# A change to a kernel

A Trainium2 kernel in raw Bass. Each change is traced through the code before it is run; then its result is given, and at the end why.

## The kernel

This version passes the check below. Parts that the changes do not touch are left out, as marked.

~~~python
from contextlib import ExitStack
import concourse.bass as bass
from concourse import mybir
F32 = mybir.dt.float32
F32R = mybir.dt.float32r
U32 = mybir.dt.uint32
ALU = mybir.AluOpType
ACT = mybir.ActivationFunctionType
AX = mybir.AxisListType
P = 128
B, S, D = 16, 100, 256
NTOK = B * S
SC = 361
H = 16
DC = D // P
# ... lines 16 to 22 left out
E = 8
HID0, HID1 = 1024, 256
HC0, HC1 = HID0 // P, HID1 // P
TC = 400
NTC = NTOK // TC
BPC = TC // S
LN_EPS = 1e-5
# ... lines 30 to 40 left out
def wait(eng, sem, value):
    if isinstance(value, int) and value <= 0:
        return
    eng.wait_ge(sem, value)
# ... lines 45 to 48 left out
    for sem, value in waits:
# ... lines 50 to 56 left out
def allocate_persistent(nc, ctx, t):
    def sb(name, shape, dt=F32):
        return ctx.enter_context(nc.sbuf_tensor(name, shape, dt))
    t.x = sb("x_rows", [S, B, D])
    t.xT = [sb(f"xnormT_{k}", [P, DC, NTOK], F32R) for k in ("hi", "lo")]
    t.ident = sb("identity", [P, P])
# ... lines 63 to 66 left out
    t.tanh_g = sb("tanh_g", [S, 4])
    t.minus_half = sb("minus_half", [S, B])
    t.mv0 = sb("mean_var0", [S, B, 2])
    t.rstd0 = sb("rstd0", [S, B])
    t.xn = sb("xnorm_rows", [S, D])
def prepare(nc, t, dram, inputs):
    with ExitStack() as ctx:
        def sem(name):
            return ctx.enter_context(nc.semaphore(name))
# ... lines 76 to 79 left out
        turned, high_ready, low_ready = sem("pre_turned"), sem("pre_high"), sem("pre_low")
        stats_ready, ident_ready = sem("pre_stats_ready"), sem("pre_ident_ready")
        weights_low, q_low = sem("pre_weights_low"), sem("pre_q_low")
        stats = ctx.enter_context(nc.sbuf_tensor("pre_stats", [S, B, 6], F32))
        var_eps = ctx.enter_context(nc.sbuf_tensor("pre_var_eps", [S, B], F32))
        xn = [ctx.enter_context(nc.sbuf_tensor(f"pre_xn{k}", [S, D], F32)) for k in range(4)]
        ps = [ctx.enter_context(nc.psum_tensor(f"pre_ps{k}", [P, DC, S], F32)) for k in range(4)]
# ... lines 87 to 90 left out
        def _(sp):
# ... lines 92 to 100 left out
            sp.wait_ge(inputs.rows_in, 64)
        @block.gpsimd
        def _(pool):
            pool.memset(t.ident[:], 0.0).then_inc(pool_own, 1)
            pool.memset(t.minus_half[:], -0.5).then_inc(pool_own, 1)
# ... lines 106 to 120 left out
        def _(act):
            act.wait_ge(g_in, 32)
            act.activation(t.tanh_g[:], t.gate_rows[:], ACT.Tanh).then_inc(act_own, 1)
# ... lines 124 to 131 left out
            for b in range(B):
# ... lines 133 to 136 left out
                act.wait_ge(turned, b + 1)
                act.copy(t.xT[0][:, :, b * S:(b + 1) * S], ps[b % 4][:]).then_inc(high_ready, 1)
        @block.vector
        def _(dve):
            for k in range(2):
                dve.wait_ge(x_in[k], 16)
                for b in range(k * HALF, (k + 1) * HALF):
                    dve.bn_stats(stats[:, b, :], t.x[:, b, :]).then_inc(dve_own, 1)
# ... lines 145 to 148 left out
            for b in range(B + 2):
# ... lines 150 to 152 left out
                if b < B:
                    if b >= 4:
                        dve.wait_ge(turned, b - 3)
                    dve.tensor_scalar(xn[b % 4][:], t.x[:, b, :], t.mv0[:, b, 0:1], t.rstd0[:, b:b + 1],
                                      ALU.subtract, ALU.mult).then_inc(xn_ready, 1)
                if b >= 2:
                    c = b - 2
                    dve.wait_ge(high_ready, c + 1)
                    cols = slice(c * S, (c + 1) * S)
                    dve.tensor_tensor(t.xT[1][:, :, cols], ps[c % 4][:], t.xT[0][:, :, cols].bitcast(F32),
                                      ALU.subtract).then_inc(low_ready, 1)
            inputs.split_low(dve, "q", q_low)
        @block.tensor
        def _(pe):
            pe.wait_ge(ident_ready, 1)
            for b in range(B):
# ... lines 169 to 173 left out
                ins.then_inc(turned, 1)
LAG_T, LAG_V = 2, 3
RING = 3
PAIRS = B // 2
class Job:
    def __init__(self, part, kind, batch, args, step):
        self.part, self.kind, self.batch, self.args, self.step = part, kind, batch, args, step
# ... lines 181 to 217 left out
    if odd and h in (1, 3):
# ... lines 219 to 222 left out
class Plan:
    def __init__(self, side_jobs, prologue, act_kinds, dve_kinds):
        self.kinds = {"act": act_kinds, "dve": dve_kinds}
        self.jobs, count = [], {"all": 0, "act": 0, "dve": 0}
        for part in PARTS:
            if part == "last":
                for key in count:
                    count[key] += (PAIRS - 3) * self.per[key]
            before = dict(count)
            for where, (kind, batch, args) in self._listed(part, side_jobs, prologue):
                job = Job(part, kind, batch, args, where)
                job.n, job.n_act, job.n_dve = count["all"], count["act"], count["dve"]
                count["all"] += 1
                count["act"] += kind in act_kinds
                count["dve"] += kind in dve_kinds
                self.jobs.append(job)
            if part == "middle":
                self.per = {key: count[key] - before[key] for key in count}
                assert self.per["all"] % RING == 0
# ... lines 242 to 258 left out
    def before(self, job, far=RING):
# ... lines 260 to 268 left out
class AttentionInputs:
    def __init__(self, nc, ctx, t, dram, layer):
        L0 = layer == 0
        n = f"a{layer}_"
        nch = CH0 if L0 else DC
        width = nch * P
        def sb(name, shape, dt=F32):
            return ctx.enter_context(nc.sbuf_tensor(n + name, shape, dt))
        def parts(name, shape):
            return [sb(f"{name}_{k}", shape, F32R) for k in ("hi", "lo")]
        def sem(name):
            return ctx.enter_context(nc.semaphore(n + name))
        self.nc, self.t, self.dram, self.n = nc, t, dram, n
        self.L0, self.nch, self.width, self.pre = L0, nch, width, f"L{layer}_xattn_"
        self.wq, self.wk, self.wv = (parts(w, [P, DC, width]) for w in ("wq", "wk", "wv"))
        self.wo = parts("wo", [P, nch, D])
        self.ctx_raw = sb("ctx_raw", [P, DC, SC])
        self.cT = [parts(f"ctxT{k}", [P, DC, CW]) for k in range(2)]
        self.bv_rows, self.bo_rows = sb("bv_rows", [S, width]), sb("bo_rows", [S, D])
        if L0:
            self.gamma, self.beta = sb("gamma_rows", [S, D]), sb("beta_rows", [S, D])
        self.w_in = {k: sem(f"w{k}_loaded") for k in "kqvo"}
        self.w_high, self.rows_in = sem("weights_high"), sem("rows_loaded")
        self.ctx_in, self.ctx_high, self.ctx_low = sem("ctx_loaded"), sem("ctx_high"), sem("ctx_low")
        self.scale = {"k": 1.0, "q": DK0 ** -0.5 if L0 else -(DK1 ** -0.5), "v": 1.0, "o": 1.0}
        self.parts = {"k": self.wk, "q": self.wq, "v": self.wv, "o": self.wo}
# ... lines 295 to 297 left out
    def load(self, sp):
# ... lines 299 to 305 left out
        sp.dma_start(self.bo_rows[:], self.dram[self.pre + "bo"].to_broadcast([S, D])).then_inc(self.rows_in, 16)
# ... lines 307 to 311 left out
    def split_context_high(self, act):
        act.wait_ge(self.ctx_in, 16)
        act.copy(self.cT[0][0][:, :, 0:SC], self.ctx_raw[:]).then_inc(self.ctx_high, 1)
    def split_context_low(self, pool):
        pool.wait_ge(self.ctx_high, 1)
        pool.tensor_tensor(self.cT[0][1][:, :, 0:SC], self.ctx_raw[:], self.cT[0][0][:, :, 0:SC].bitcast(F32),
                           ALU.subtract).then_inc(self.ctx_low, 1)
# ... lines 319 to 331 left out
def attention(nc, t, dram, layer, inputs):
# ... lines 333 to 349 left out
    with ExitStack() as ctx:
        def sb(name, shape, dt=F32):
            return ctx.enter_context(nc.sbuf_tensor(n + name, shape, dt))
        def ps(name):
            return ctx.enter_context(nc.psum_tensor(n + name, [P, 512], F32))
        def parts(name, shape):
            return [sb(f"{name}_{k}", shape, F32R) for k in ("hi", "lo")]
        def sem(name):
            return ctx.enter_context(nc.semaphore(n + name))
# ... lines 359 to 370 left out
        stats = sb("bn_stats", [S, 2, 6])
        mv = sb("mean_var", [S, 2, 2])
        var_eps = sb("var_eps", [S, 2])
        rstd = sb("rstd", [S, 2])
# ... lines 375 to 396 left out
        turned, av = sem("probs_turned"), sem("values_done")
# ... lines 398 to 423 left out
        def steps(name):
            if name == "prologue":
                return []
            return [(local, h) for local in range(1 if name == "tail" else 2) for h in range(H)]
# ... lines 428 to 441 left out
        def _(sp):
            def load_context(b):
                wait(sp, ctx_high, b)
                wait(sp, ctx_low, b)
# ... lines 446 to 448 left out
            def load_mask(b, k):
                wait(sp, mask_ready, b - 1)
# ... lines 451 to 462 left out
        def _(pe):
            def job(name, pair, j):
                b = 2 * pair + j.batch
                bank, old = r_ps[j.n % RING], plan.before(j)
# ... lines 467 to 483 left out
                elif j.kind == "Q":
                    c, half = j.args
                    m = 2 * S if half is None else S
                    cols = xcols(b + (half or 0), m)
# ... lines 488 to 509 left out
            def scores_of(name, pair, local, h):
# ... lines 511 to 519 left out
                wait(pe, exped if L0 else neg_max, g - 1)
# ... lines 521 to 528 left out
            def turn(name, pair, local, h):
# ... lines 530 to 536 left out
                ins.then_inc(turned, 1)
            def values(name, pair, local, h):
                pe.wait_ge(*copied_at(pair, local, h))
                if h % hpo == 0:
                    wait(pe, o_scaled, o_per * (2 * pair + local) + h // hpo)
# ... lines 542 to 565 left out
        def _(pool):
# ... lines 567 to 582 left out
            if L0:
                pool.tensor_scalar(gamma[:], gamma[:], t.tanh_g[:, 0:1], None, ALU.mult).then_inc(scaled, 1)
                pool.tensor_scalar(beta[:], beta[:], t.tanh_g[:, 0:1], None, ALU.mult).then_inc(scaled, 1)
                pool.wait_ge(scaled, 2)
            base = 0 if L0 else 3
            def split_low(b, k):
                pool.wait_ge(ctx_high, b + 1)
                pool.tensor_tensor(cT[k][1][:, :, 0:SC], ctx_raw[:], cT[k][0][:, :, 0:SC].bitcast(F32),
                                   ALU.subtract).then_inc(ctx_low, 1)
            def inverse_root(k, stats_sem, out_sem, b, links):
                wait_apart(pool, (stats_sem, b + 1))
                pool.tensor_scalar(var_eps[:, k:k + 1], mv[:, k, 1:2], LN_EPS, None, ALU.add).then_inc(pool_chain, 1)
                pool.wait_ge(pool_chain, links + 1)
                pool.tensor_tensor(rstd[:, k:k + 1], var_eps[:, k:k + 1], t.minus_half[:, 0:1],
                                   ALU.pow).then_inc(out_sem, 1)
            def add_bv(pair, local, half):
                cols = slice(half * 512, half * 512 + 512) if L0 else slice(0, width)
                pool.wait_ge(o_scaled, o_per * (2 * pair + local) + half + 1)
                pool.tensor_tensor(o_rows[:, cols], o_rows[:, cols], bv_rows[:, cols], ALU.add).then_inc(o_biased, 1)
            def mask_queries(pair, local):
                for c in range(nch):
                    pool.wait_ge(q_parts, nch * pair + c + 1)
                    wait(pool, scores, G(pair, local, 0) - H)
# ... lines 606 to 612 left out
            def enlarge_mask(b, k, loads):
                wait_apart(pool, (mask_in[k], 16 * loads), (neg_max, H * (b - 1)))
                pool.tensor_scalar(mask_big[k][:], mask_rows[k][:], 1e9, None, ALU.mult).then_inc(mask_ready, 1)
            def part(name, pair):
# ... lines 617 to 623 left out
                for local, h in steps(name):
# ... lines 625 to 628 left out
                    if L0 and h == 6 and p is not None:
                        pool.wait_ge(base_norm, p + 1)
                        pool.tensor_tensor(xn_bo[:], xn_bo[:], bo_rows[:], ALU.add).then_inc(base_ready, 1)
# ... lines 632 to 635 left out
                    if L0 and h == 11 and p is not None:
                        pool.wait_ge(z_ready, p + 1)
                        pool.tensor_tensor(z[:], z[:], gamma[:], ALU.mult).then_inc(pool_chain, 1)
                        pool.wait_ge(pool_chain, base + 4 * p + 2)
                        pool.tensor_tensor(z[:], z[:], beta[:], ALU.add).then_inc(pool_chain, 1)
                        pool.wait_ge(pool_chain, base + 4 * p + 3)
                        pool.tensor_tensor(brow(p), brow(p), z[:], ALU.add).then_inc(x_ready, 1)
# ... lines 643 to 655 left out
        def _(act):
            biases = {"K": t.bias[:, slice(*span(f"bk{layer}"))], "Q": t.bq0s if L0 else t.bq1s}
            def split_high(b, k):
# ... lines 659 to 661 left out
                act.copy(cT[k][0][:, :, 0:SC], ctx_raw[:]).then_inc(ctx_high, 1)
            def probabilities(name, pair, local, h):
                g = G(pair, local, h)
                act.wait_ge(neg_max, g + 1)
                wait(act, turned, g - 3)
# ... lines 667 to 673 left out
            def copy_turned(pair, local, h):
                g = G(pair, local, h)
                act.wait_ge(turned, g + 1)
                wait(act, av, g - 3)
                act.copy(pT[h % 4][:], t_ps[h % 2][0:KR, 0:KT * S].rearrange("k (t s) -> k t s", s=S))\
                   .then_inc(copied[1], 1)
            def read(name, pair, j):
# ... lines 681 to 683 left out
                bank = r_ps[j.n % RING]
# ... lines 685 to 689 left out
                elif j.kind == "Q":
# ... lines 691 to 693 left out
                    if not L0:
                        wait(act, q_parts, nch * (pair + int(j.batch == 2) - 1) + c + 1)
# ... lines 696 to 726 left out
        def _(dve):
# ... lines 728 to 732 left out
            def maximum(name, pair, local, h):
                g = G(pair, local, h)
                if L0:
                    dve.wait_ge(scores, g + 1)
                    wait(dve, exped, g - 3)
# ... lines 738 to 745 left out
            def copy_turned(pair, local, h):
                g = G(pair, local, h)
                dve.wait_ge(turned, g + 1)
                wait(dve, av, g - 3)
                dve.tensor_copy(pT[h % 4][:], t_ps[h % 2][0:KR, 0:KT * S].rearrange("k (t s) -> k t s", s=S))\
                   .then_inc(copied[0], 1)
            def scale_o(pair, local, half):
                m, b = hpo, 2 * pair + local
                dve.wait_ge(av, H * b + hpo * (half + 1))
                wait(dve, o_scaled, o_per * b + half)
# ... lines 756 to 760 left out
                dve.tensor_tensor(to, o[:, :, 0:dv], row_inv[:, 0:m, None].to_broadcast([S, m, dv]),
                                  ALU.mult).then_inc(o_scaled, 1)
            def read(name, pair, j):
                b = 2 * pair + j.batch
                bank = r_ps[j.n % RING]
                if j.kind == "Q" and not L0:
# ... lines 767 to 769 left out
                    wait(dve, q_masked, 2 * nch * (pair + int(j.batch == 2)))
                    dve.tensor_copy(q_part[0][:, c, :], q_flat[:, c, :]).then_inc(q_high, 1)
                    dve.wait_ge(q_high, k + 1)
                    dve.tensor_tensor(q_part[1][:, c, :], q_flat[:, c, :], q_part[0][:, c, :].bitcast(F32),
                                      ALU.subtract).then_inc(q_parts, 1)
# ... lines 775 to 800 left out
                elif j.kind == "OP":
# ... lines 802 to 806 left out
                    if not L0:
                        dve.scalar_tensor_tensor(out=brow(b), in0=y[:], scalar=t.tanh_g[:, 1:2], in1=brow(b),
                                                 op0=ALU.mult, op1=ALU.add).then_inc(x_ready, 1)
# ... lines 810 to 815 left out
            def mean_var(k, rows, b, at, out):
                link(dve.bn_stats(stats[:, k, :], rows), b, at)
                dve.bn_aggr(mv[:, k, :], stats[:, k, :]).then_inc(out, 1)
            def part(name, pair):
# ... lines 820 to 823 left out
                for local, h in steps(name):
# ... lines 825 to 832 left out
                    if p is not None:
# ... lines 834 to 848 left out
                        if h == 13:
                            dve.wait_ge(x_rstd, p + 1)
                            dve.tensor_scalar(t.xn[:], brow(p), mv[:, 1, 0:1], rstd[:, 1:2],
                                              ALU.subtract, ALU.mult).then_inc(xn_ready, 1)
# ... lines 853 to 855 left out
class Router:
    LAST = 8
    def __init__(self, nc, ctx, t, dram, layer, banks):
        def sb(name, shape, dt=F32):
            return ctx.enter_context(nc.sbuf_tensor(n + name, shape, dt))
        def sem(name):
            return ctx.enter_context(nc.semaphore(n + name))
        n = f"r{layer}_"
        self.t, self.dram, self.layer, self.banks = t, dram, layer, banks
        self.nr = nr = NR if layer == 0 else E
        self.w_raw = sb("w_raw", [P, DC, nr])
        self.w = [sb(f"w_{k}", [P, DC, nr], F32R) for k in ("hi", "lo")]
        self.bias = sb("bias_rows", [S, nr])
        self.logitT = sb("logitT", [nr, NTOK])
        self.logit = sb("logit", [S, B, nr])
        self.prob = sb("prob", [S, B, E])
        self.lang = sb("lang", [S, B, 4])
        self.mix = sb("mix", [S, B, 4])
        self.one = sb("one_per_token", [S, B])
        self.inv = sb("inverse", [S, B])
        self.top = sb("top8", [S, B, E])
        self.index = sb("index", [S, B, E], U32)
        self.index_f = sb("index_f", [S, B, 2])
        self.iota = sb("iota", [S, E])
        self.hit = [sb(f"hit{k}", [S, B, E]) for k in range(2)]
        self.gates = sb("gates", [S, B, E])
        self.w_in, self.w_split, self.chain = sem("w_loaded"), sem("w_split"), sem("dve_chain")
        self.logits_done, self.logits_read, self.logit_turned = (
            sem("logits_done"), sem("logits_read"), sem("logit_turned"))
        self.ask_exp, self.exp_done = sem("ask_exp"), sem("exp_done")
        self.gates_ready, self.gates_turned, self.gatesT_ready, self.gates_out = (
            sem("gates_ready"), sem("gates_turned"), sem("gatesT_ready"), sem("gates_stored"))
        self.links = 0
# ... lines 889 to 894 left out
    def store_gates(self, sp):
        sp.wait_ge(self.gatesT_ready, NTC)
# ... lines 897 to 907 left out
    def turn_logits(self, pe):
        pe.wait_ge(self.logits_read, NTC)
# ... lines 910 to 949 left out
    def softmax_start(self, dve, to, x, m):
        self.link(dve, dve.tensor_reduce(self.one[:], x, AX.X, ALU.max))
        dve.tensor_tensor(to, x, self.per_token(self.one, m), ALU.subtract).then_inc(self.ask_exp, 1)
# ... lines 953 to 960 left out
    def stage(self, dve, k):
        L0, logit, mix, lang, prob, top = self.layer == 0, self.logit, self.mix, self.lang, self.prob, self.top
        turned = self.banks[0][0:S, 0:B * self.nr].rearrange("s (b e) -> s b e", e=self.nr)
# ... lines 964 to 971 left out
        if L0 and k == 1:
            self.softmax_end(dve, lang[:], 4, 0)
            self.link(dve, dve.tensor_tensor(mix[:, :, 0:3], lang[:, :, 0:3], lang[:, :, 1:4], ALU.add))
            self.link(dve, dve.tensor_copy(mix[:, :, 3:4], lang[:, :, 3:4]))
        if k == 2:
            if L0:
                for e in range(0, E, 4):
                    ins = dve.scalar_tensor_tensor(out=logit[:, :, e:e + 4], in0=mix[:], scalar=0.1,
                                                   in1=logit[:, :, e:e + 4], op0=ALU.mult, op1=ALU.add)
                self.link(dve, ins)
            self.softmax_start(dve, prob[:], logit[:, :, 0:E], E)
        if k == 3:
            self.softmax_end(dve, prob[:], E, 1 if L0 else 0)
# ... lines 985 to 992 left out
        if k == 6:
            dve.tensor_copy(self.index_f[:], self.index[:, :, 0:2])
            self.link(dve, dve.tensor_tensor(self.one[:], top[:, :, 0], top[:, :, 1], ALU.add))
            if not L0:
                self.link(dve, dve.tensor_scalar(self.one[:], self.one[:], 1e-20, None, ALU.add))
            self.link(dve, dve.reciprocal(self.inv[:], self.one[:]))
        if k == 7:
            dve.tensor_tensor(top[:, :, 0:2], top[:, :, 0:2], self.per_token(self.inv, 2), ALU.mult)
            for i in range(2):
                ins = dve.tensor_tensor(self.hit[i][:], self.iota[:, None, :].to_broadcast([S, B, E]),
                                        self.per_token(self.index_f[:, :, i], E), ALU.is_equal)
            self.link(dve, ins)
        if k == 8:
            for i in range(2):
                ins = dve.tensor_tensor(self.hit[i][:], self.hit[i][:], self.per_token(top[:, :, i], E), ALU.mult)
# ... lines 1008 to 1014 stand in the diff
        def sb(name, shape, dt=F32):
            return ctx.enter_context(nc.sbuf_tensor(n + name, shape, dt))
        def ps(name):
            return ctx.enter_context(nc.psum_tensor(n + name, [P, 512], F32))
        def sem(name):
            return ctx.enter_context(nc.semaphore(n + name))
        w1 = [[sb(f"w1_{k}{p}", [P, DC, HID0], F32R) for p in ("hi", "lo")] for k in range(2)]
        w2 = [[sb(f"w2_{k}{p}", [P, HC0, D], F32R) for p in ("hi", "lo")] for k in range(2)]
        raw = [sb(f"w_raw{k}", [P, 1024]) for k in range(4)]
        b2 = sb("b2_rows", [E, D])
        gate = [sb(f"gate{k}", [P, NTOK]) for k in range(2)]
        h = [sb(f"hidden{k}", [P, TC]) for k in range(4)]
        h_parts = [[sb(f"hidden{k}{p}", [P, TC], F32R) for p in ("hi", "lo")] for k in range(4)]
        gated = [sb(f"gated{k}", [P, TC]) for k in range(DC)]
        h_ps = [ps(f"ps_hidden{k}") for k in range(2)]
        spare = [ps(f"ps_spare{k}") for k in range(2)]
        y_ps = [[ps(f"ps_y{k}{d}") for d in range(DC)] for k in range(2)]
        raw_in = [sem(f"raw_in{k}") for k in range(4)]
        w_high, w_low, b2_in = sem("w_high"), sem("w_low"), sem("b2_loaded")
        gate_in = [sem(f"gate_loaded{k}") for k in range(2)]
        init_done, init_read = sem("init_done"), sem("init_read")
        hidden, activated, high, split = sem("hidden_done"), sem("activated"), sem("hidden_high"), sem("hidden_split")
# ... lines 1037 to 1046 stand in the diff
                part("middle", i)
            part("last", E // 2 - 1)
            part("tail", E // 2)
        def steps(name):
            return [(e, c, k) for e in range(2) for c in range(NTC) for k in range(HC0)]
        def step_no(pair, e, c, k):
            return 2 * STEPS * pair + STEPS * e + HC0 * c + k
        @block.sync
        def _(sp):
            def load(e, k):
                wait(sp, w_low, 4 * e + k - 3)
                e_ = slice(e, e + 1) if isinstance(e, int) else bass.ds(e, 1)
# ... lines 1059 to 1061 left out
                else:
                    rows = slice((k - 2) * 4 * P, (k - 1) * 4 * P)
                    sp.dma_start(raw[k][:].rearrange("p (c d) -> p c d", d=D),
                                 dram["L0_ffn_w2"][e_, rows, :].rearrange("a (c p) d -> p (a c) d", p=P))\
                        .then_inc(raw_in[k], 16)
            def load_gate(e, slot):
                wait(sp, y_read, NTC * (e - 1))
# ... lines 1069 to 1079 left out
            with sp.Fori(1, E // 2) as i:
# ... lines 1081 to 1086 left out
        def raw_piece(k):
            return raw[k][:] if k < 2 else raw[k][:].rearrange("p (c d) -> p c d", d=D)
        @block.gpsimd
        def _(pool):
            def low(e, slot, k):
                pool.wait_ge(w_high, 4 * e + k + 1)
                to = w_piece(slot, k)
                pool.tensor_tensor(to[1], raw_piece(k), to[0].bitcast(F32), ALU.subtract).then_inc(w_low, 1)
            def add_up(name, pair, e, c):
                m = NTC * (2 * pair + e) + c
                if name == "first" and m < NTC:
                    pool.wait_ge(init_read, DC * (m + 1))
                for d in range(DC):
                    pool.wait_ge(y_read, m + 1)
                    acc = t.accT[:, d, c * TC:(c + 1) * TC]
                    ins = pool.tensor_tensor(acc, acc, gated[d][:], ALU.add)
                ins.then_inc(summed, 1)
            for k in range(4):
                low(0, 0, k)
            def part(name, pair):
                for e, c in ((e, c) for e in range(2) for c in range(NTC)):
                    if name == "tail":
                        if (e, c) == (0, 0):
                            add_up(name, pair, -1, NTC - 1)
                        continue
                    if not (name == "first" and e == 0 and c == 0):
# ... lines 1113 to 1118 stand in the diff
            def high_of(e, slot, k):
                act.wait_ge(raw_in[k], 16 * (e + 1))
                wait(act, y_done, STEPS * (e - 1))
                act.copy(w_piece(slot, k)[0], raw_piece(k)).then_inc(w_high, 1)
# ... lines 1123 to 1129 stand in the diff
                    b = t.bias[:, at:at + 1] if isinstance(at, int) else t.bias[:, bass.ds(at, 1)]
                    act.activation(h[k % 4][:], h_ps[k % 2][:, 0:TC], ACT.Gelu, bias=b).then_inc(activated, 1)
                    if k == 5 and not (name == "last" and e == 1):
                        high_of(2 * pair + e + 1, 1 - e, c)
                    if name == "first" and s in EXP_AT:
                        router.exponents(act, EXP_AT[s])
                    if name == "first" and s - 1 in INIT_AT:
                        c = INIT_AT[s - 1]
                        act.wait_ge(init_done, c + 1)
                        for d in range(DC):
                            ins = act.copy(t.accT[:, d, c * TC:(c + 1) * TC], spare[d][:, 0:TC])
                            ins.then_inc(init_read, 1)
            walk(act, part)
        @block.vector
# ... lines 1144 to 1149 stand in the diff
                dve.wait_ge(gate_in[e % 2], 16 * (pair + 1 + e // 2))
                wait(dve, summed, m)
                for d in range(DC):
                    ins = dve.tensor_tensor(gated[d][:], y_ps[c % 2][d][:, 0:TC],
                                            gate[e % 2][:, c * TC:(c + 1) * TC], ALU.mult)
                ins.then_inc(y_read, 1)
# ... lines 1156 to 1162 stand in the diff
                    if name == "first" and s in COPY_AT:
                        router.copy_gates(dve, COPY_AT[s])
                    dve.wait_ge(activated, s + 1)
                    wait(dve, y_done, s - 3)
                    dve.tensor_copy(h_parts[k % 4][0][:], h[k % 4][:]).then_inc(high, 1)
                    dve.wait_ge(high, s + 1)
                    dve.tensor_tensor(h_parts[k % 4][1][:], h[k % 4][:], h_parts[k % 4][0][:].bitcast(F32),
                                      ALU.subtract).then_inc(split, 1)
                    if k == 2 and not (name == "first" and e == 0 and c <= 1):
                        read_y(pair, e if c else e - 1, (c - 1) % NTC)
                    if name == "first" and (e, c, k) == (0, 2, 0):
# ... lines 1174 to 1179 stand in the diff
            router.logits(pe)
            router.turn_logits(pe)
            def start_sums(c):
                if c == 0:
                    pe.wait_ge(b2_in, 16)
                    pe.wait_ge(router.gatesT_ready, NTC)
                wait(pe, init_read, DC * c)
                for d in range(DC):
                    ins = pe.matmul(spare[d][:, 0:TC], b2[:, d * P:(d + 1) * P],
                                    t.gatesT[:, c * TC:(c + 1) * TC], start=True, stop=True)
                ins.then_inc(init_done, 1)
            def hidden_of(pair, e, c, k):
# ... lines 1192 to 1194 left out
                wait(pe, activated, s - 1)
                for d in range(DC):
                    ins = three_pass(pe, h_ps[k % 2][:, 0:TC], [x[:, d, k * P:(k + 1) * P] for x in w1[e]],
                                     [x[:, d, c * TC:(c + 1) * TC] for x in t.xT], d == 0, d == DC - 1)
                ins.then_inc(hidden, 1)
            def output_of(pair, e, c, k):
                s = step_no(pair, e, c, k)
                m = NTC * (2 * pair + e) + c
                pe.wait_ge(split, s + 1)
                if k == 0:
                    wait(pe, y_read, m - 1)
                for d in range(DC):
                    ins = three_pass(pe, y_ps[c % 2][d][:, 0:TC], [x[:, k, d * P:(d + 1) * P] for x in w2[e % 2]],
                                     [x[:] for x in h_parts[k % 4]], k == 0, k == HC0 - 1)
                ins.then_inc(y_done, 1)
            def part(name, pair):
                for e, c, k in steps(name):
# ... lines 1212 to 1217 stand in the diff
                    output_of(pair, back // STEPS, back % STEPS // HC0, back % HC0)
                    if name == "first" and s in TURN_AT:
                        router.turn_gates(pe, TURN_AT[s])
# ... lines 1221 to 1241 stand in the diff
        @block.sync
        def _(sp):
            inputs.load(sp)
# ... lines 1245 to 1303 stand in the diff
        @block.scalar
        def _(act):
# ... lines 1306 to 1314 stand in the diff
    W = DC * HID1 + HC1 * D
    n = "e1_"
    with ExitStack() as ctx:
        def sb(name, shape, dt=F32):
            return ctx.enter_context(nc.sbuf_tensor(n + name, shape, dt))
        def ps(name):
            return ctx.enter_context(nc.psum_tensor(n + name, [P, 512], F32))
        def sem(name):
            return ctx.enter_context(nc.semaphore(n + name))
        w = [sb(f"w_{p}", [P, NE, W], F32R) for p in ("hi", "lo")]
        raw = [sb(f"w_raw{k}", [P, W]) for k in range(2)]
        b2 = sb("b2_rows", [E, D])
        gate = [sb(f"gate{k}", [P, E, TC]) for k in range(2)]
# ... lines 1328 to 1332 left out
        y_ps = [[ps(f"ps_y{k}{d}") for d in range(DC)] for k in range(2)]
# ... lines 1334 to 1337 left out
        hidden, activated, gated, high, split = (
            sem("hidden_done"), sem("activated"), sem("gated"), sem("hidden_high"), sem("hidden_split"))
        y_done, y_read, turned, x_done, stored = (
            sem("y_done"), sem("y_read"), sem("turned"), sem("x_done"), sem("stored"))
        router = Router(nc, ctx, t, dram, 1, h_ps)
        with nc.Block() as block:
            @block.sync
            def _(sp):
                def load(e):
# ... lines 1347 to 1349 left out
                    a = dram["L1_ffn_up_w"][e] if e < E else dram["L1_ffn_sh_up_w"]
# ... lines 1351 to 1361 left out
            def _(pool):
                for e in range(NE):
                    pool.wait_ge(w_high, e + 1)
                    pool.tensor_tensor(w[1][:, e, :], raw[e % 2][:], w[0][:, e, :].bitcast(F32),
                                       ALU.subtract).then_inc(w_low, 1)
            @block.scalar
            def _(act):
                def high_of(e):
                    act.wait_ge(raw_in[e % 2], 32 * (e // 2 + 1))
                    act.copy(w[0][:, e, :], raw[e % 2][:]).then_inc(w_high, 1)
# ... lines 1372 to 1397 left out
        steps = [(e, k) for e in range(NE) for k in range(HC1)]
        @block.sync
        def _(sp):
            def load_gates(c):
                wait(sp, gated, E * HC1 * (c - 1))
# ... lines 1403 to 1406 left out
            for b in range(B):
                sp.wait_ge(x_done, b + 1)
# ... lines 1409 to 1411 left out
        def _(act):
            def read_y(c):
                act.wait_ge(y_done, STEPS * (c + 1))
                wait(act, turned, BPC * c)
# ... lines 1416 to 1420 left out
            def part(name, c):
                for e, k in steps if name != "tail" else ():
                    s = STEPS * c + HC1 * e + k
                    act.wait_ge(hidden, s + 1)
                    wait(act, split, s - 2)
# ... lines 1426 to 1434 left out
        def _(dve):
            def finish(b):
                dve.wait_ge(turned, b + 1)
                dve.scalar_tensor_tensor(out=t.x[:, b, :], in0=o_ps[0:S, 0:D], scalar=t.tanh_g[:, 3:4],
                                         in1=t.x[:, b, :], op0=ALU.mult, op1=ALU.add).then_inc(x_done, 1)
            def part(name, c):
                for e, k in steps if name != "tail" else ():
                    s = STEPS * c + HC1 * e + k
                    dve.wait_ge(activated, s + 1)
                    wait(dve, y_done, s - 2)
                    src = h[s % 3]
                    if e < E:
# ... lines 1447 to 1449 left out
                        dve.tensor_tensor(src[:], h[s % 3][:], gate[c % 2][:, e, :], ALU.mult).then_inc(gated, 1)
                        dve.wait_ge(gated, E * HC1 * c + HC1 * e + k + 1)
                    dve.tensor_copy(h_parts[s % 3][0][:], src[:]).then_inc(high, 1)
                    dve.wait_ge(high, s + 1)
                    dve.tensor_tensor(h_parts[s % 3][1][:], src[:], h_parts[s % 3][0][:].bitcast(F32),
                                      ALU.subtract).then_inc(split, 1)
# ... lines 1456 to 1462 left out
        def _(pe):
            pe.wait_ge(b2_in, 16)
            def hidden_of(c, e, k):
                s = STEPS * c + HC1 * e + k
                wait(pe, activated, s - 2)
# ... lines 1468 to 1471 left out
            def output_of(c, e, k):
                s = STEPS * c + HC1 * e + k
                if e == 0 and k == 0:
                    wait(pe, y_read, c - 1)
                    for d in range(DC):
                        pe.matmul(y_ps[c % 2][d][:, 0:TC], b2[:, d * P:(d + 1) * P],
                                  t.gatesT[:, c * TC:(c + 1) * TC], start=True, stop=False)
                pe.wait_ge(split, s + 1)
                for d in range(DC):
                    ins = three_pass(pe, y_ps[c % 2][d][:, 0:TC], [x[:, e, k, d * P:(d + 1) * P] for x in down],
                                     [x[:] for x in h_parts[s % 3]], False, (e, k) == (NE - 1, HC1 - 1))
                ins.then_inc(y_done, 1)
            def turn(b):
                c, j = b // BPC, b % BPC
                pe.wait_ge(y_read, c + 1)
                wait(pe, x_done, b)
                for d in range(DC):
                    ins = pe.transpose(o_ps[0:S, d * P:(d + 1) * P], yT[:, d, j * S:(j + 1) * S], t.ident[:])
                ins.then_inc(turned, 1)
            def part(name, c):
                for e, k in steps:
                    at = HC1 * e + k
                    if name != "tail":
                        hidden_of(c, e, k)
                    back = at - LAG_Y
                    if not (name == "first" and back < 0 or name == "tail" and back >= 0):
                        output_of(c + back // STEPS, back % STEPS // HC1, back % HC1)
                    if name not in ("first", "tail") and at in OUT_STEPS:
                        turn(BPC * (c - 1) + OUT_STEPS.index(at))
                if name == "tail":
                    for j in range(BPC):
                        turn(BPC * (c - 1) + j)
            walk(pe, part)
def flamingo_layers(nc, dram, out):
    t = Core()
    with ExitStack() as persistent:
        allocate_persistent(nc, persistent, t)
        with ExitStack() as ctx:
            inputs = AttentionInputs(nc, ctx, t, dram, 0)
            prepare(nc, t, dram, inputs)
# ... lines 1512 to 1522 stand in the diff
            experts1(nc, t, dram, out)
_PLAIN = ["x", "g_xattn", "g_ffn"] + [f"L{l}_xattn_W{k}" for l in range(2) for k in "qkvo"] + [
    "L0_ffn_w1", "L0_ffn_w2", "L0_ffn_b2", "L1_ffn_up_w", "L1_ffn_down_w", "L1_ffn_down_b",
    "L1_ffn_sh_up_w", "L1_ffn_sh_down_w"]
_ROWS = ["L0_xattn_bv", "L0_xattn_bo", "L0_xattn_ln_gamma", "L0_xattn_ln_beta", "L1_xattn_bv", "L1_xattn_bo"]
def kernel(**inputs):
    import numpy as _np
    import concourse.bacc as _bacc
    from concourse import mybir as _mybir
    from concourse.bass_utils import run_bass_kernel_spmd as _run
    a = {k: _np.asarray(v) for k, v in inputs.items()}
# ... lines 1534 to 1545 left out
    arrays, dram = {}, {}
    for name, v in sent.items():
        v = _np.ascontiguousarray(v)
        arrays[f"in_{name}_dram"] = v
        dram[name] = nc.dram_tensor(f"in_{name}_dram", v.shape, _mybir.dt.from_np(v.dtype), kind="ExternalInput").ap()
    dram["gates"] = nc.dram_tensor("gates_scratch", (E, NTOK), _mybir.dt.float32, kind="Internal").ap()
    out = nc.dram_tensor("out_0_dram", (B, S, D), _mybir.dt.float32, kind="ExternalOutput").ap()
# ... lines 1553 to 1555 left out
~~~

## The check

Each version is built for the chip and then run in the instruction-level simulator with its race detector on. The run must end, and the outputs must be finite and agree with the reference within bounds. A version can fail by a data race, a semaphore race, a deadlock, NaN or inf, wrong values, a read of memory that it has not written, or a refusal by the build. The simulator fills memory that was never written with NaN and refuses most reads of bytes that still belong to an earlier tile. The race detector takes semaphore waits and drains, with what follows from them, as order. Queue order serves between TensorE's matmuls and transposes, except in the row-tile case below; on another engine it does not order a compute instruction's write after an earlier compute instruction's read, whatever the distance. It also counts as data races, when nothing orders them, two engines on one PSUM bank and 32-partition quadrant, reads included; two matmuls from different row tiles of one tiling mode into one bank and quadrant; and two Pool instructions in which different Q7 cores both read or both write the same 16 partitions, the cores being counted from each operand's start partition. A wait on an engine's compute instruction covers its earlier compute instructions. Most reads of SBUF or PSUM bytes last written under another tensor's name are refused, padding included.

## Change 1, to the kernel above

~~~diff
--- before.py
+++ after.py
@@ -1008,7 +1008,7 @@
             self.link(dve, ins)
             dve.tensor_tensor(self.gates[:], self.hit[0][:], self.hit[1][:], ALU.add).then_inc(self.gates_ready, 1)
 LAG_Y = 2
-def experts0(nc, t, dram):
+def experts0(nc, t, dram, closing):
     STEPS = NTC * HC0
     n = "e0_"
     with ExitStack() as ctx:
@@ -1037,10 +1037,18 @@
         y_done, y_read, summed = sem("y_done"), sem("y_read"), sem("summed")
         router = Router(nc, ctx, t, dram, 0, spare)
         block = ctx.enter_context(nc.Block())
+        closing.use(spare[0:1], spare[1:2])
         STAGE_AT = {0: 0, 2: 1, 3: 2, 5: 3, 6: 4, 7: 5, 8: 6, 9: 7, 10: 8}
         EXP_AT = {1: 0, 4: 1}
         TURN_AT, COPY_AT = {11: (0, 1), 12: (2, 3)}, {12: (0, 1), 13: (2, 3)}
         INIT_AT = {14 + c: c for c in range(NTC)}
+        def closed_at(name, s, k):
+            if name == "last" and s >= STEPS or name == "tail":
+                s += 2 * STEPS if name == "tail" else 0
+                b, odd = divmod(s - STEPS - 12 - k, 2)
+                if odd == 0 and 0 <= b < N_CLOSED:
+                    return b
+            return None
         def walk(eng, part):
             part("first", 0)
             with eng.Fori(1, E // 2 - 1) as i:
@@ -1113,6 +1121,14 @@
                         add_up(name, pair, e if c else e - 1, (c - 1) % NTC)
                     if not (name == "last" and e == 1):
                         low(2 * pair + e + 1, 1 - e, c)
+                        continue
+                    for k in range(HC0):
+                        if (b := closed_at(name, STEPS + HC0 * c + k, 1)) is not None:
+                            closing.root(pool, b)
+                if name == "tail":
+                    for s in range(HC0):
+                        if (b := closed_at(name, s, 1)) is not None:
+                            closing.root(pool, b)
             walk(pool, part)
         @block.scalar
         def _(act):
@@ -1123,7 +1139,11 @@
             for k in range(4):
                 high_of(0, 0, k)
             def part(name, pair):
-                for e, c, k in steps(name) if name != "tail" else ():
+                for e, c, k in steps(name):
+                    if (b := closed_at(name, STEPS * e + HC0 * c + k, 4)) is not None:
+                        closing.high(act, b)
+                    if name == "tail":
+                        continue
                     s = step_no(pair, e, c, k)
                     wait_apart(act, (hidden, s + 1), (split, s - 3))
                     at = (2 * pair + e) * HC0 + k
@@ -1144,6 +1164,13 @@
         def _(dve):
             router.split_weights(dve)
             router.copy_logits(dve)
+            def close(name, s):
+                if (b := closed_at(name, s, 4)) is not None:
+                    closing.low(dve, b)
+                if (b := closed_at(name, s, 2)) is not None:
+                    closing.norm(dve, b)
+                if (b := closed_at(name, s, 1)) is not None:
+                    closing.add_to_x(dve, b)
             def read_y(pair, e, c):
                 m = NTC * (2 * pair + e) + c
                 dve.wait_ge(y_done, HC0 * (m + 1))
@@ -1156,7 +1183,8 @@
             def part(name, pair):
                 for e, c, k in steps(name):
                     if name == "tail":
-                        if (e, c, k) == (0, 0, 0):
+                        close(name, STEPS * e + HC0 * c + k)
+                        if (e, c, k) == (0, 0, 1):
                             read_y(pair, -1, NTC - 1)
                         continue
                     s = step_no(pair, e, c, k)
@@ -1174,6 +1202,7 @@
                         read_y(pair, 0, 0)
                     if name == "first" and s in STAGE_AT:
                         router.stage(dve, STAGE_AT[s])
+                    close(name, STEPS * e + HC0 * c + k)
             walk(dve, part)
         @block.tensor
         def _(pe):
@@ -1212,6 +1241,11 @@
                     s = STEPS * e + HC0 * c + k
                     if name != "tail":
                         hidden_of(pair, e, c, k)
+                    if (b := closed_at(name, s, 0)) is not None:
+                        pe.wait_ge(summed, NTC * (E - 1) + b // BPC + 1)
+                        closing.turn_y(pe, b)
+                    if (b := closed_at(name, s, 3)) is not None:
+                        closing.turn_x(pe, b)
                     back = STEPS * e + HC0 * c + k - LAG_Y
                     if name == "first" and back < 0 or name == "tail" and back >= 0:
                         continue
@@ -1221,21 +1255,80 @@
                     if name == "first" and s in INIT_AT:
                         start_sums(INIT_AT[s])
             walk(pe, part)
-def close_layer0(nc, t, inputs):
+class Closing:
+    def __init__(self, nc, ctx, t):
+        n = "c_"
+        def sb(name, shape):
+            return ctx.enter_context(nc.sbuf_tensor(n + name, shape, F32))
+        def sem(name):
+            return ctx.enter_context(nc.semaphore(n + name))
+        self.t = t
+        self.stats = [sb(f"stats{k}", [S, 6]) for k in range(2)]
+        self.mv = [sb(f"mean_var{k}", [S, 2]) for k in range(4)]
+        self.var_eps, self.rstd = sb("var_eps", [S, 4]), sb("rstd", [S, 4])
+        self.xn = [sb(f"xnorm{k}", [S, D]) for k in range(2)]
+        self.y_turned, self.x_done, self.stats_done = sem("y_turned"), sem("x_done"), sem("stats_done")
+        self.mv_done, self.eps_done, self.root_done = sem("mv_done"), sem("eps_done"), sem("root_done")
+        self.xn_done, self.x_turned, self.high_done, self.low_done = (
+            sem("xn_done"), sem("x_turned"), sem("high_done"), sem("low_done"))
+    def use(self, y_banks, x_banks):
+        self.y_banks, self.x_banks = y_banks, x_banks
+    def turn_y(self, pe, i):
+        m = len(self.y_banks)
+        wait(pe, self.x_done, i - m + 1)
+        for d in range(DC):
+            ins = pe.transpose(self.y_banks[i % m][0:S, d * P:(d + 1) * P],
+                               self.t.accT[:, d, i * S:(i + 1) * S], self.t.ident[:])
+        ins.then_inc(self.y_turned, 1)
+    def add_to_x(self, dve, i):
+        t = self.t
+        dve.wait_ge(self.y_turned, i + 1)
+        dve.scalar_tensor_tensor(out=t.x[:, i, :], in0=self.y_banks[i % len(self.y_banks)][0:S, 0:D],
+                                 scalar=t.tanh_g[:, 2:3], in1=t.x[:, i, :],
+                                 op0=ALU.mult, op1=ALU.add).then_inc(self.x_done, 1)
+        dve.wait_ge(self.x_done, i + 1)
+        dve.bn_stats(self.stats[i % 2][:], t.x[:, i, :]).then_inc(self.stats_done, 1)
+        dve.wait_ge(self.stats_done, i + 1)
+        wait(dve, self.xn_done, i - 3)
+        dve.bn_aggr(self.mv[i % 4][:], self.stats[i % 2][:]).then_inc(self.mv_done, 1)
+    def root(self, pool, i):
+        k = i % 4
+        pool.wait_ge(self.mv_done, i + 1)
+        pool.tensor_scalar(self.var_eps[:, k:k + 1], self.mv[k][:, 1:2], LN_EPS, None, ALU.add)\
+            .then_inc(self.eps_done, 1)
+        pool.wait_ge(self.eps_done, i + 1)
+        pool.tensor_tensor(self.rstd[:, k:k + 1], self.var_eps[:, k:k + 1], self.t.minus_half[:, 0:1],
+                           ALU.pow).then_inc(self.root_done, 1)
+    def norm(self, dve, i):
+        dve.wait_ge(self.root_done, i + 1)
+        wait(dve, self.x_turned, i - 1)
+        dve.tensor_scalar(self.xn[i % 2][:], self.t.x[:, i, :], self.mv[i % 4][:, 0:1],
+                          self.rstd[:, i % 4:i % 4 + 1], ALU.subtract, ALU.mult).then_inc(self.xn_done, 1)
+    def turn_x(self, pe, i):
+        m = len(self.x_banks)
+        pe.wait_ge(self.xn_done, i + 1)
+        wait(pe, self.low_done, i - m + 1)
+        for d in range(DC):
+            ins = pe.transpose(self.x_banks[i % m][:, d * S:(d + 1) * S], self.xn[i % 2][:, d * P:(d + 1) * P],
+                               self.t.ident[0:S, 0:S])
+        ins.then_inc(self.x_turned, 1)
+    def turned(self, i):
+        bank = self.x_banks[i % len(self.x_banks)]
+        return bank[:, 0:DC * S].rearrange("p (c s) -> p c s", s=S)
+    def high(self, act, i):
+        act.wait_ge(self.x_turned, i + 1)
+        act.copy(self.t.xT[0][:, :, i * S:(i + 1) * S], self.turned(i)).then_inc(self.high_done, 1)
+    def low(self, dve, i):
+        cols = slice(i * S, (i + 1) * S)
+        dve.wait_ge(self.high_done, i + 1)
+        dve.tensor_tensor(self.t.xT[1][:, :, cols], self.turned(i), self.t.xT[0][:, :, cols].bitcast(F32),
+                          ALU.subtract).then_inc(self.low_done, 1)
+N_CLOSED = 10
+def close_layer0(nc, t, closing, inputs):
     with ExitStack() as ctx:
-        def sem(name):
-            return ctx.enter_context(nc.semaphore("c_" + name))
-        stats = [ctx.enter_context(nc.sbuf_tensor(f"c_stats{k}", [S, 6], F32)) for k in range(2)]
-        mv = [ctx.enter_context(nc.sbuf_tensor(f"c_mv{k}", [S, 2], F32)) for k in range(4)]
-        var_eps = ctx.enter_context(nc.sbuf_tensor("c_var_eps", [S, 4], F32))
-        rstd = ctx.enter_context(nc.sbuf_tensor("c_rstd", [S, 4], F32))
-        xn = [ctx.enter_context(nc.sbuf_tensor(f"c_xn{k}", [S, D], F32)) for k in range(2)]
-        y_ps = [ctx.enter_context(nc.psum_tensor(f"c_ps_y{k}", [S, D], F32)) for k in range(3)]
-        x_ps = [ctx.enter_context(nc.psum_tensor(f"c_ps_x{k}", [P, DC, S], F32)) for k in range(3)]
-        y_turned, x_done, stats_done = sem("y_turned"), sem("x_done"), sem("stats_done")
-        mv_done, eps_done, root_done, xn_done = sem("mv_done"), sem("eps_done"), sem("root_done"), sem("xn_done")
-        x_turned, high_done, low_done = sem("x_turned"), sem("high_done"), sem("low_done")
-        weights_low, q_low = sem("weights_low"), sem("q_low")
+        banks = [ctx.enter_context(nc.psum_tensor(f"c_ps{k}", [P, 512], F32)) for k in range(6)]
+        closing.use(banks[0:3], banks[3:6])
+        weights_low, q_low = (ctx.enter_context(nc.semaphore(k)) for k in ("c_weights_low", "c_q_low"))
         inputs.stage(ctx)
         block = ctx.enter_context(nc.Block())
         L2, L3 = 2, 3
@@ -1245,59 +1338,25 @@
             sp.wait_ge(inputs.rows_in, 32)
         @block.tensor
         def _(pe):
-            for b in range(B + L2):
+            for b in range(N_CLOSED, B + L2):
                 if b < B:
-                    if b >= 3:
-                        pe.wait_ge(x_done, b - 2)
-                    for d in range(DC):
-                        ins = pe.transpose(y_ps[b % 3][:, d * P:(d + 1) * P], t.accT[:, d, b * S:(b + 1) * S],
-                                           t.ident[:])
-                    ins.then_inc(y_turned, 1)
-                if b >= L2:
-                    c = b - L2
-                    pe.wait_ge(xn_done, c + 1)
-                    if c >= 3:
-                        pe.wait_ge(low_done, c - 2)
-                    for d in range(DC):
-                        ins = pe.transpose(x_ps[c % 3][:, d, :], xn[c % 2][:, d * P:(d + 1) * P],
-                                           t.ident[0:S, 0:S])
-                    ins.then_inc(x_turned, 1)
+                    closing.turn_y(pe, b)
+                if b - L2 >= N_CLOSED:
+                    closing.turn_x(pe, b - L2)
         @block.vector
         def _(dve):
-            for b in range(B + L3):
+            for b in range(N_CLOSED, B + L3):
                 if b < B:
-                    dve.wait_ge(y_turned, b + 1)
-                    dve.scalar_tensor_tensor(out=t.x[:, b, :], in0=y_ps[b % 3][:], scalar=t.tanh_g[:, 2:3],
-                                             in1=t.x[:, b, :], op0=ALU.mult, op1=ALU.add).then_inc(x_done, 1)
-                    dve.wait_ge(x_done, b + 1)
-                    dve.bn_stats(stats[b % 2][:], t.x[:, b, :]).then_inc(stats_done, 1)
-                    dve.wait_ge(stats_done, b + 1)
-                    if b >= 4:
-                        dve.wait_ge(xn_done, b - 3)
-                    dve.bn_aggr(mv[b % 4][:], stats[b % 2][:]).then_inc(mv_done, 1)
-                if 1 <= b <= B:
-                    c = b - 1
-                    dve.wait_ge(root_done, c + 1)
-                    if c >= 2:
-                        dve.wait_ge(x_turned, c - 1)
-                    dve.tensor_scalar(xn[c % 2][:], t.x[:, c, :], mv[c % 4][:, 0:1], rstd[:, c % 4:c % 4 + 1],
-                                      ALU.subtract, ALU.mult).then_inc(xn_done, 1)
-                if b >= L3:
-                    c = b - L3
-                    cols = slice(c * S, (c + 1) * S)
-                    dve.wait_ge(high_done, c + 1)
-                    dve.tensor_tensor(t.xT[1][:, :, cols], x_ps[c % 3][:], t.xT[0][:, :, cols].bitcast(F32),
-                                      ALU.subtract).then_inc(low_done, 1)
+                    closing.add_to_x(dve, b)
+                if N_CLOSED <= b - 1 < B:
+                    closing.norm(dve, b - 1)
+                if b - L3 >= N_CLOSED:
+                    closing.low(dve, b - L3)
             inputs.split_low(dve, "q", q_low)
         @block.gpsimd
         def _(pool):
-            for b in range(B):
-                k = b % 4
-                pool.wait_ge(mv_done, b + 1)
-                pool.tensor_scalar(var_eps[:, k:k + 1], mv[k][:, 1:2], LN_EPS, None, ALU.add).then_inc(eps_done, 1)
-                pool.wait_ge(eps_done, b + 1)
-                pool.tensor_tensor(rstd[:, k:k + 1], var_eps[:, k:k + 1], t.minus_half[:, 0:1],
-                                   ALU.pow).then_inc(root_done, 1)
+            for b in range(N_CLOSED, B):
+                closing.root(pool, b)
             inputs.split_context_low(pool)
             for k in "kvo":
                 inputs.split_low(pool, k, weights_low)
@@ -1306,9 +1365,8 @@
             inputs.split_context_high(act)
             for k in "kqvo":
                 inputs.split_high(act, k)
-            for b in range(B):
-                act.wait_ge(x_turned, b + 1)
-                act.copy(t.xT[0][:, :, b * S:(b + 1) * S], x_ps[b % 3][:]).then_inc(high_done, 1)
+            for b in range(N_CLOSED, B):
+                closing.high(act, b)
 def experts1(nc, t, dram, out):
     NE = E + 1
     STEPS = NE * HC1
@@ -1512,11 +1570,12 @@
             attention(nc, t, dram, 0, inputs)
         with ExitStack() as ctx:
             t.accT = ctx.enter_context(nc.sbuf_tensor("accT", [P, DC, NTOK], F32))
+            closing = Closing(nc, ctx, t)
             with ExitStack() as gates:
                 t.gatesT = gates.enter_context(nc.sbuf_tensor("gatesT0", [E, NTOK], F32))
-                experts0(nc, t, dram)
+                experts0(nc, t, dram, closing)
             inputs = AttentionInputs(nc, ctx, t, dram, 1)
-            close_layer0(nc, t, inputs)
+            close_layer0(nc, t, closing, inputs)
             attention(nc, t, dram, 1, inputs)
         with ExitStack() as ctx:
             t.gatesT = ctx.enter_context(nc.sbuf_tensor("gatesT1", [E, NTOK], F32))
~~~

### Trace

**Step 1, the hunks in order.**
- `experts0` takes `closing` and calls `closing.use(spare[0:1], spare[1:2])`: one y bank and one x bank. `closed_at` maps a step to a batch.
- Pool: `closing.root` is added in the last expert's trips and the tail.
- ACT: `closing.high` comes first in a step, and the tail now iterates.
- DVE: `close` (low, norm, add_to_x) ends each step before the tail, and the tail's `read_y` moves from k=0 to k=1.
- PE: `turn_y` waits on `summed`; `turn_x` is added.
- `Closing` holds stats, mv, var_eps, rstd, xn and ten semaphores.
- `close_layer0` handles batches 10 to 15 with six full-bank PSUM tensors.
- `flamingo_layers` builds `Closing` after accT.

**Step 2, closed_at by hand.** STEPS = 4*8 = 32. In "last", b = (s-44-k)/2 when that is even; the tail adds 64.
- turn_y(b): PE, s=44+2b (44..62).
- add_to_x(b) and root(b): s=45+2b (45..63).
- norm(b): s=46+2b (46..64).
- turn_x(b): s=47+2b (47..65).
- high(b) and low(b): s=48+2b (48..66).

Negative quotients fail `0 <= b`, and "middle" returns None, so no register enters the arithmetic. Each of the ten batches gets every stage exactly once. Pool's tail loop finds only b=10 at s=1, which is rejected; root(9) was issued at s=63.

**Step 3, is accT complete when turn_y reads it?** The wait is `summed` ≥ `NTC * (E - 1) + b // BPC + 1`, that is 29 for b 0..3, 30 for 4..7 and 31 for 8, 9. `add_up` has m = 4*(2*3+1)+c = 28+c, and its increment brings summed to m+1. So 29 means chunk 0 has its final addition. Later `add_up` calls write other chunks. Both d slices precede the increment on the same engine, and the wait covers them. Closed.

**Step 4, can PE's wait on summed form a cycle?** At PE s=44, outputs through local step 41 are issued, so y_done reaches 192+42 = 234. DVE's read_y(28) at s=42 needs 8*29 = 232, which is available. Pool reaches add_up(28) at c=1 after trip c=0, which has no roots.

Next, Pool runs root(0) and root(1) (s=45, 47), then add_up(29). That needs y_read 30 from DVE s=50. There `read_y` stands before `close`, so norm(2), which needs root(2) behind add_up(29), comes later. read_y(29) needs 240 outputs, ending with local output 47 at PE s=49. In that step turn_x(1) needs only norm(1) and low(0), both DVE s=48. turn_y(4) at PE s=52 needs summed 30, already reachable.

The last such trip repeats it: read_y(30) at s=58 precedes norm(6). It needs 248 outputs, through PE s=57. turn_y(8) at s=60 then gets summed 31. No cycle.

**Step 5, a cycle through ACT, DVE and PE?** For batch b:
- turn_x at PE 47+2b needs norm at DVE 46+2b. That DVE step needs activation 46+2b, whose hidden matmul PE issued one step earlier.
- high at the start of ACT step 48+2b needs only PE 47+2b.
- low at DVE 48+2b follows high.
- With one x bank, turn_x(i) needs low(i-1) at DVE 46+2i, one step earlier.
- With one y bank, turn_y(i) needs add_to_x(i-1) at DVE 43+2i, also one step earlier.

Every edge points to an earlier step or to an earlier position in it.

**Step 6, the tail.** DVE s=0: low(8) needs high(8) (ACT tail s=0) and turn_x(8) (PE s=63); norm(9) follows. PE s=0 issues an output. PE s=1 does turn_x(9), needing xn_done 10 and low_done 9, both from DVE s=0, then the final output. DVE s=1 then runs read_y(31), needing 256 outputs; placed at k=1 it follows norm(9), on which PE's final output depends through turn_x(9). DVE s=2 does low(9) after ACT's high(9). Pool's tail add_up(31) then gets y_read 32. It ends.

**Step 7, does high overwrite xT columns still needed?** xT is read by `hidden_of` of the last expert: chunk 0 at s 32..39, chunk 1 at 40..47, chunk 2 at 48..55. Batch 0 is written after x_turned 1 (PE s=47), batch 4 after PE s=55, batch 8 after PE s=63. The x_turned increment stands on a transpose issued after those matmuls; the Trainium skill's TensorE page says matmuls complete in program order, and the check lets a wait cover earlier instructions. DVE's low follows through high_done. This was the most dangerous new write, and `act.wait_ge(self.x_turned, i + 1)` closes it.

**Step 8, spare banks.** They served the router and `start_sums` in "first". ACT's init copies are long before activations that `hidden_of` waits on; DVE's router reads precede splits that `output_of` waits on. Within closing, spare[0] alternates PE and DVE through y_turned and x_done. spare[1] goes PE, ACT, DVE, PE through x_turned, high_done and low_done. The Trainium skill's PSUM page makes same-bank reads by ACT and DVE collide; `dve.wait_ge(self.high_done, i + 1)` separates them.

**Step 9, small buffers, where DVE queue order does not serve.**
- stats[i%2]: bn_stats(i) overwrites what bn_aggr(i-2) read. Norm(i-2) earlier on DVE waited root_done i-1, hence mv_done i-1. Ordered.
- mv[i%4]: bn_aggr waits xn_done i-3, so norm(i-4), and root(i-4) through root_done.
- var_eps and rstd column k: root(i) waits mv_done i+1, which carries that same chain.
- xn[i%2]: norm waits x_turned i-1.
- t.x: bn_stats waits x_done; norm comes after root.

Each semaphore is incremented by one engine only.

**Step 10, operands.** turn_y writes [100,128] from a [128,100] fp32 slice with the 128 identity. turn_x writes [128,100] from [100,128] with `ident[0:S, 0:S]`. The y bank is read on rows 0..99, columns 0..255, all written; `turned` reads 200 columns on 128 partitions, all written. Pool touches SBUF only, from partition 0. The two pointer scalars of norm are both fp32.

**Step 11, close_layer0.** At b=10 counters stand at 10. turn_y(10) waits x_done 8; add_to_x(10) waits y_turned 11 and reads banks[1], written under the same name. turn_x(10) at PE b=12 needs norm(10) from DVE b=11. turn_x(13) at PE b=15 needs low(10), DVE b=13. At the end, b=18, low(15) follows high(15). Stats slot 0 at b=10 was last read by bn_aggr(8), before norm(9).

**Step 12, space.** Closing adds about 2.2 KB per partition. The printed tensors of experts0 come to roughly 190 KB, against the Trainium skill's 208 KiB usable; the margin is far over 5 KiB. Layer 1 attention has much narrower weights than layer 0. The left-out sizes are not guessed.

**Step 13, weighing.** No fault was found. The riskiest access is ACT writing xT during the last expert, held by the x_turned wait. The next risk is Pool's interleaving of add_up and root, which read_y before `close` keeps free of a cycle. The forecast is that the version passes.

Verdict before the run: it passes the check (chance of passing: 88 in 100).

### Result

The version passed the check.

## Why change 1 passed

A near version failed with a data race:

~~~text
PsumBankConflict: PSUM bank conflict (core 0): Activation READ(e0_ps_spare1) and the earlier DVE READ(e0_ps_spare1) both use PSUM bank 3, partitions 0-31, and nothing orders them: the earlier instruction is DVE instruction #1706 and engine Activation is only synchronized with DVE instructions through #1701.
Prior Instruction I-8331 : DVE TensorTensor wait:S[c_high_done]>=8 out=[dt.float32r@xnormT_lo_set+700:[[3200, 128], [1600, 2], [1, 100]]] in=[dt.float32@e0_ps_spare1_set:[[512, 128], [1, 200]], dt.float32@xnormT_hi_set+700:[[3200, 128], [1600, 2], [1, 100]]] op=AluOpType.subtract  update:S[c_low_done]++1
[cut]
~~~

From that version to this one:

~~~diff
--- before.py
+++ after.py
@@ -1045,5 +1045,5 @@
         def closed_at(name, s, k):
             if name == "last" and s >= STEPS or name == "tail":
-                s += STEPS if name == "tail" else 0
+                s += 2 * STEPS if name == "tail" else 0
                 b, odd = divmod(s - STEPS - 12 - k, 2)
                 if odd == 0 and 0 <= b < N_CLOSED:
@@ -1184,7 +1184,7 @@
                 for e, c, k in steps(name):
                     if name == "tail":
-                        if (e, c, k) == (0, 0, 0):
+                        close(name, STEPS * e + HC0 * c + k)
+                        if (e, c, k) == (0, 0, 1):
                             read_y(pair, -1, NTC - 1)
-                        close(name, STEPS * e + HC0 * c + k)
                         continue
                     s = step_no(pair, e, c, k)
~~~

The easiest place to break is the step offset that carries the pipeline from "last" into the tail. "last" covers steps 0..63, so `s += 2 * STEPS if name == "tail" else 0` makes the first tail step 64. `high(8)`, `low(8)` and `norm(9)` then fall at 64, `turn_x(9)` at 65, `high(9)` and `low(9)` at 66, and every batch gets each stage once.

With `s += STEPS` the tail restarts at 32, so PE, ACT and DVE list the batches from 0 again, `high(0)` at tail step 16. Its wait, `x_turned` at least 1, was met long before. The message names the earlier DVE read, `low(7)` (`c_high_done` >= 8, columns from 700), from step 62 of "last". The later Activation read is one of those repeats, in program order first `high(0)`: after `high(7)` ACT reads this bank only in them and in `high(8)` and `high(9)`, which wait for `x_turned` 9 and so for `low_done` 8, while nothing makes a repeat wait for `low(7)`.

In this version the next ACT read is `high(8)`. It waits for `x_turned` 9, and `turn_x(8)` first waits for `low_done` 8, so the chain orders it behind `low(7)`.

The deciding rule is in the check and the message: two engines on one PSUM bank and quadrant conflict, reads included. The Trainium skill's PSUM page says the same collision raises an error on trn2.

The trace in hindsight. The forecast was right. Steps 2, 5 and 8 decided it: batch numbers once each, every edge to an earlier step or to an earlier position in it, and the x bank going PE, ACT, DVE, PE.

Step 2 has one false line: "Pool's tail loop finds only b=10 at s=1". Recounted, s=1, 3, 5, 7 give 10, 11, 12, 13, all rejected by `b < N_CLOSED`; the conclusion stands.

The counts in steps 3, 4, 6, 7, 9 and 11 agree with the code. Step 12 rested partly on left-out sizes, as it said; the build settles that the kernel fits. The run also settles the doubts over a cycle between `add_up` and `root`, and over `high` writing xT during the last expert.

To carry over. When a software pipeline runs on into a tail loop, compute the step number at the seam and check that each item's stage occurs once. A repeated stage meets its counting waits at once, and its bank accesses can lose their order.
